# A change to a kernel

A Trainium2 kernel in Tile. Each change is traced through the code before it is run; then its result is given, and at the end why.

## The inputs

From the reference program:

~~~python
kernel_name = 'mk_decoder_preln_d1_seqx_r8_2d640b'
~~~

The reference program's inputs, by name, type and shape:

~~~text
x: float32 [8, 128, 512]
ctx_4096: float32 [8, 128, 512]
L0_attn_w_q: float32 [512, 4096]
L0_attn_w_k: float32 [512, 1024]
L0_attn_w_v: float32 [512, 1024]
L0_attn_w_o: float32 [4096, 512]
L0_ffn_gate_qweight: int32 [64, 1376]
L0_ffn_gate_scales: float16 [4, 1376]
L0_ffn_gate_zeros: int32 [4, 172]
L0_ffn_up_qweight: int32 [64, 1376]
L0_ffn_up_scales: float16 [4, 1376]
L0_ffn_up_zeros: int32 [4, 172]
L0_ffn_down_qweight: int32 [172, 512]
L0_ffn_down_scales: float16 [11, 512]
L0_ffn_down_zeros: int32 [11, 64]
~~~

## The kernel

This version passes the check below.

~~~python
from contextlib import ExitStack
import concourse.bass as bass
import concourse.tile as tile
from concourse import mybir
from concourse.masks import make_identity
from concourse._compat import with_exitstack
F32 = mybir.dt.float32
F32R = mybir.dt.float32r
F16 = mybir.dt.float16
BF16 = mybir.dt.bfloat16
I32 = mybir.dt.int32
I8 = mybir.dt.int8
AF = mybir.ActivationFunctionType
ALU = mybir.AluOpType
PSUM = bass.MemoryType.PSUM
P = 128
B = 8
H = 512
KT = 4
NG = 8
GH = 4
NH = 32
HB = 4
TH = 512
INTER = 1376
NFT = 11
EPS = 1e-5
SCALE = 128 ** -0.5
BIG = 3.0e38
NEG = -1.0e37
TINY = 1.0e-20
@with_exitstack
def tile_decoder(
    ctx: ExitStack,
    tc: tile.TileContext,
    x: bass.AP,
    cx: bass.AP,
    wq: bass.AP,
    wk: bass.AP,
    wv: bass.AP,
    wo: bass.AP,
    gq: bass.AP,
    gs: bass.AP,
    gz: bass.AP,
    uq: bass.AP,
    us: bass.AP,
    uz: bass.AP,
    dq: bass.AP,
    dsc: bass.AP,
    dz: bass.AP,
    out: bass.AP,
):
    nc = tc.nc
    def pool(name, bufs=1, **kw):
        return tc.alloc_tile_pool(name=name, bufs=bufs, **kw)
    const = pool("const")
    xres = pool("xres")
    small = pool("small", 4)
    nqp = pool("nq")
    ident = const.tile([P, P], F32, name="ident")
    make_identity(nc, ident)
    mask = const.tile([P, P], F32, name="mask")
    nc.gpsimd.memset(mask, 0.0)
    nc.gpsimd.affine_select(
        mask, mask, [[-1, P]], ALU.is_ge, NEG, base=0, channel_multiplier=1
    )
    mhalf = const.tile([P, 1], F32, name="mhalf")
    nc.vector.memset(mhalf, -0.5)
    sh = const.tile([P, 1], I32, name="sh")
    nc.gpsimd.iota(sh, [[0, 1]], base=0, channel_multiplier=1)
    nc.vector.tensor_scalar(sh, sh, 7, 2, ALU.bitwise_and, ALU.logical_shift_left)
    xr = [xres.tile([P, H], F32, name=f"xr{b}", tag=f"xr{b}") for b in range(B)]
    for b in range(B):
        nc.sync.dma_start(xr[b], x[b])
    def split(hi, lo, src, lo_eng=None):
        nc.scalar.copy(hi, src)
        (lo_eng or nc.vector).tensor_tensor(lo, src, hi.bitcast(F32), ALU.subtract)
    def mm3(ps, parts, start=True, stop=True):
        n = len(parts)
        for i, (lh, ll, rh, rl) in enumerate(parts):
            nc.tensor.matmul(ps, lh, rh, start=start and i == 0, stop=False)
            nc.tensor.matmul(ps, lh, rl, start=False, stop=False)
            nc.tensor.matmul(ps, ll, rh, start=False, stop=stop and i == n - 1)
    def layernorm(dst, src):
        st = small.tile([P, 6], F32, name="st", tag="st")
        mv = small.tile([P, 2], F32, name="mv", tag="mv")
        nc.vector.bn_stats(st, src)
        nc.vector.bn_aggr(mv, st)
        rs = small.tile([P, 1], F32, name="rs", tag="rs")
        nc.vector.tensor_scalar(rs, mv[:, 1:2], EPS, None, ALU.add)
        rstd = small.tile([P, 1], F32, name="rstd", tag="rstd")
        nc.gpsimd.tensor_tensor(rstd, rs, mhalf, ALU.pow)
        nc.vector.tensor_scalar(dst, src, mv[:, 0:1], rstd, ALU.subtract, ALU.mult)
    psum = pool("psum", space=PSUM)
    BANKS = {"j": 2, "s": 2, "t": 1, "a": 1, "o": 2}
    def bank(tag, shape, name):
        return psum.tile(shape, F32, name=name, tag=tag, bufs=BANKS[tag])
    work = pool("work", 2)
    vp = pool("v", 8)
    kp = pool("k", 2)
    wop = pool("wo", 5)
    qp = pool("q", 6)
    hp = pool("hT", side="right")
    wqp = pool("wq", 5, side="right")
    wkp = pool("wk", 1, side="right")
    wvp = pool("wv", 1, side="right")
    rawp = pool("raw", 4, side="right")
    hT = [
        [hp.tile([P, KT, TH], F32R, name=f"hT{p}{h}", tag=f"hT{p}{h}") for h in range(2)]
        for p in "hl"
    ]
    def prep(wpool, shape, src, name):
        raw = rawp.tile(shape, F32, name="raw", tag="raw")
        nc.sync.dma_start(raw, src)
        hi = wpool.tile(shape, F32R, name=name + "h", tag=name + "h")
        lo = wpool.tile(shape, F32R, name=name + "l", tag=name + "l")
        split(hi, lo, raw, nc.gpsimd)
        return hi, lo
    wq_t, wk_t, wv_t, wo_t = {}, {}, {}, {}
    q_t, k_t, v_t = {}, {}, {}
    def prep_wq(h):
        wq_t[h] = prep(
            wqp,
            [P, KT, P],
            wq[:, h * P : (h + 1) * P].rearrange("(kt p) d -> p kt d", p=P),
            "wq",
        )
    def prep_wk(g):
        wk_t[g] = prep(
            wkp,
            [P, KT, P],
            wk[:, g * P : (g + 1) * P].rearrange("(kt p) d -> p kt d", p=P),
            "wk",
        )
    def prep_wv(pr, i):
        wv_t[pr, i] = prep(
            wvp,
            [P, 2, 2 * P],
            wv[i * 2 * P : (i + 1) * 2 * P, pr * 2 * P : (pr + 1) * 2 * P].rearrange(
                "(kt p) d -> p kt d", p=P
            ),
            f"wv{i}",
        )
    def prep_wo(h):
        wo_t[h] = prep(wop, [P, H], wo[h * P : (h + 1) * P, :], "wo")
    def transpose4(src, tag):
        ps = bank(tag, [P, KT, P], "ps_x")
        for k in range(KT):
            nc.tensor.transpose(ps[:, k, :], src[:, k * P : (k + 1) * P], ident)
        return ps
    def load_h(b):
        half, bb = divmod(b, HB)
        h1 = work.tile([P, H], F32, name="h1", tag="s")
        layernorm(h1, xr[b])
        ps = transpose4(h1, "j")
        cs = slice(bb * P, (bb + 1) * P)
        split(hT[0][half][:, :, cs], hT[1][half][:, :, cs], ps)
    def proj_q(g, half, j):
        h = g * GH + j
        wh, wl = wq_t[h]
        ps = bank("j", [P, TH], "ps_q")
        mm3(
            ps,
            [
                (wh[:, k, :], wl[:, k, :], hT[0][half][:, k, :], hT[1][half][:, k, :])
                for k in range(KT)
            ],
        )
        qh = qp.tile([P, TH], F32R, name="qh", tag="qh")
        ql = qp.tile([P, TH], F32R, name="ql", tag="ql")
        split(qh, ql, ps)
        q_t[half, j] = qh, ql
    def proj_k(g, half):
        wh, wl = wk_t[g]
        ps = bank("j", [P, HB, P], "ps_k")
        mm3(
            ps.rearrange("p b t -> p (b t)"),
            [
                (wh[:, k, :], wl[:, k, :], hT[0][half][:, k, :], hT[1][half][:, k, :])
                for k in range(KT)
            ],
        )
        k2 = kp.tile([P, HB, 2, P], F32R, name="k2", tag="k2")
        split(k2[:, :, 0, :], k2[:, :, 1, :], ps)
        k_t[half] = k2
    def proj_v(pr, b):
        half, bb = divmod(b, HB)
        cs = slice(bb * P, (bb + 1) * P)
        ps = bank("j", [P, 2 * P], "ps_v")
        parts = []
        for k in range(KT):
            wh, wl = wv_t[pr, k // 2]
            parts.append(
                (
                    hT[0][half][:, k, cs],
                    hT[1][half][:, k, cs],
                    wh[:, k % 2, :],
                    wl[:, k % 2, :],
                )
            )
        mm3(ps, parts)
        vh = vp.tile([P, 2 * P], F32R, name="vh", tag="vh")
        vl = vp.tile([P, 2 * P], F32R, name="vl", tag="vl")
        split(vh, vl, ps)
        v_t[pr, b] = vh, vl
    def softmax_rows(s, psums, nheads, masked):
        negm = small.tile([P, nheads], F32, name="negm", tag="negm")
        sums = small.tile([P, nheads], F32, name="sums", tag="sums")
        rec = small.tile([P, nheads], F32, name="rec", tag="rec")
        j = 0
        for ps in psums:
            n = ps.shape[1]
            if masked:
                nc.vector.tensor_tensor(
                    s[:, j : j + n, :],
                    ps[:, :, P : 2 * P],
                    mask.unsqueeze(1).to_broadcast([P, n, P]),
                    ALU.add,
                )
            else:
                nc.scalar.copy(s[:, j : j + n, :], ps[:, :, P : 2 * P])
            for i in range(n):
                nc.vector.tensor_tensor_reduce(
                    s[:, j + i, :],
                    ps[:, i, 0:P],
                    s[:, j + i, :],
                    -SCALE,
                    BIG,
                    ALU.add,
                    ALU.min,
                    negm[:, j + i : j + i + 1],
                )
            j += n
        for i in range(nheads):
            nc.scalar.activation(
                s[:, i, :],
                s[:, i, :],
                AF.Exp,
                bias=negm[:, i : i + 1],
                scale=-1.0,
                accum_out=sums[:, i : i + 1],
            )
        nc.vector.reciprocal(rec, sums)
        nc.vector.tensor_tensor(
            s, s, rec.unsqueeze(2).to_broadcast([P, nheads, P]), ALU.mult
        )
    st_p = {}
    st_t = {}
    st_a = {}
    def att_s(g, b):
        half, bb = divmod(b, HB)
        k2 = k_t[half]
        cs = slice(bb * P, (bb + 1) * P)
        pss = []
        for jp in range(2):
            ps = bank("s", [P, 2, 2 * P], "ps_sc")
            for i in range(2):
                qh, ql = q_t[half, 2 * jp + i]
                rhs = k2[:, bb, :, :].rearrange("p a t -> p (a t)")
                nc.tensor.matmul(ps[:, i, :], qh[:, cs], rhs, start=True, stop=False)
                nc.tensor.matmul(ps[:, i, :], ql[:, cs], rhs, start=False, stop=True)
            pss.append(ps)
        s = work.tile([P, GH, P], F32, name="s", tag="s")
        softmax_rows(s, pss, GH, True)
        st_p[g, b] = s
    def att_t(g, b):
        pr = st_p.pop((g, b))
        ps = bank("t", [P, GH, P], "ps_pt")
        for j in range(GH):
            nc.tensor.transpose(ps[:, j, :], pr[:, j, :], ident)
        th = work.tile([P, GH * P], F32R, name="th", tag="th")
        tl = work.tile([P, GH * P], F32R, name="tl", tag="tl")
        split(th, tl, ps.rearrange("p a t -> p (a t)"))
        st_t[g, b] = th, tl
    def att_v(g, b):
        th, tl = st_t.pop((g, b))
        vh, vl = v_t[g // 2, b]
        cs = slice((g % 2) * P, (g % 2 + 1) * P)
        ps = bank("a", [P, GH * P], "ps_at")
        mm3(ps, [(vh[:, cs], vl[:, cs], th, tl)])
        ah = work.tile([P, GH * P], F32R, name="ah", tag="ah")
        al = work.tile([P, GH * P], F32R, name="al", tag="al")
        split(ah, al, ps)
        st_a[g, b] = ah, al
    def att_o(g, b):
        ah, al = st_a.pop((g, b))
        ps = bank("o", [P, H], "ps_o")
        parts = []
        for j in range(GH):
            wh, wl = wo_t[g * GH + j]
            js = slice(j * P, (j + 1) * P)
            parts.append((ah[:, js], al[:, js], wh, wl))
        mm3(ps, parts)
        nc.vector.tensor_tensor(xr[b], ps, xr[b], ALU.add)
    n8 = {
        "g": nqp.tile([P, KT, INTER], I8, name="n8g"),
        "u": nqp.tile([P, KT, INTER], I8, name="n8u"),
        "d": nqp.tile([P, NFT, H], I8, name="n8d"),
    }
    quant = {
        "g": (gq, gz, gs, KT, INTER),
        "u": (uq, uz, us, KT, INTER),
        "d": (dq, dz, dsc, NFT, H),
    }
    sT = {}
    rT = {}
    def col_scales(m):
        _, _, src, ngr, n = quant[m]
        nt = (n + P - 1) // P
        sT[m] = nqp.tile([P, nt, ngr], F32, name="sT" + m)
        nc.gpsimd.memset(sT[m], 1.0)
        for c0 in range(0, n, H):
            cw = min(n - c0, H)
            s16 = rawp.tile([P, 2 * H], F16, name="s16", tag="raw")
            nc.sync.dma_start(s16[:ngr, :cw], src[:, c0 : c0 + cw])
            s32 = rawp.tile([P, H], F32, name="s32", tag="raw")
            nc.vector.tensor_copy(s32[:ngr, :cw], s16[:ngr, :cw])
            for k in range(0, cw, P):
                w = min(P, cw - k)
                ps = bank("j", [P, 16], "ps_st")
                nc.tensor.transpose(ps[:w, :ngr], s32[:ngr, k : k + w], ident[:ngr, :ngr])
                nc.scalar.copy(sT[m][:w, (c0 + k) // P, :], ps[:w, :ngr])
        rT[m] = nqp.tile([P, nt, ngr], F32, name="rT" + m)
        nc.vector.tensor_scalar(rT[m], sT[m], 0.0, TINY, ALU.is_equal, ALU.mult)
        nc.vector.tensor_tensor(sT[m], sT[m], rT[m], ALU.add)
        nc.vector.reciprocal(rT[m], sT[m])
        nc.vector.tensor_tensor(
            rT[m][:, :, : ngr - 1], sT[m][:, :, : ngr - 1], rT[m][:, :, 1:], ALU.mult
        )
    def dequant(m, g, c0, c1):
        qsrc, zsrc, _, _, _ = quant[m]
        n = c1 - c0
        rows = min(16, qsrc.shape[0] - g * 16)
        p = rows * 8
        qr = rawp.tile([P, H], I32, name="qr", tag="raw")
        nc.sync.dma_start(
            qr[:p, :n],
            qsrc[g * 16 : g * 16 + rows, c0:c1]
            .rearrange("r n -> r () n")
            .to_broadcast([rows, 8, n]),
        )
        zw = rawp.tile([P, H // 8], I32, name="zw", tag="zw", bufs=2)
        nc.sync.dma_start(zw[:p, : n // 8], zsrc[g : g + 1, c0 // 8 : c1 // 8].to_broadcast([p, n // 8]))
        zi = rawp.tile([P, H // 8, 8], I32, name="zi", tag="zi", bufs=1)
        for e in range(8):
            nc.vector.tensor_scalar(
                zi[:p, : n // 8, e],
                zw[:p, : n // 8],
                4 * e,
                15,
                ALU.logical_shift_right,
                ALU.bitwise_and,
            )
        qi = rawp.tile([P, H], I32, name="qi", tag="qi", bufs=1)
        nc.vector.tensor_scalar(
            qi[:p, :n], qr[:p, :n], sh[:p], 15, ALU.logical_shift_right, ALU.bitwise_and
        )
        nc.vector.scalar_tensor_tensor(
            n8[m][:p, g, c0:c1],
            qi[:p, :n],
            -1.0,
            zi[:p, : n // 8, :].rearrange("p a e -> p (a e)"),
            ALU.add,
            ALU.subtract,
        )
    chunks = []
    for m in "gud":
        _, _, _, ngr, n = quant[m]
        for g in range(ngr):
            for c0 in range(0, n, H):
                chunks.append((m, g, c0, min(n, c0 + H)))
    prep_wk(0)
    for j in range(GH):
        prep_wq(j)
    for b in range(HB):
        load_h(b)
    prep_wv(0, 0)
    prep_wv(0, 1)
    proj_k(0, 0)
    for j in range(GH):
        proj_q(0, 0, j)
    for b in range(HB):
        proj_v(0, b)
    for b in range(HB, B):
        load_h(b)
    for j in range(GH):
        prep_wo(j)
    fl = {}
    xt = {"x": "j", "s": "s", "o": "o"}
    def x0(b):
        c = xa.tile([P, H], F32, name="c", tag="c")
        nc.sync.dma_start(c, cx[b])
        ch = xa.tile([P, H], F32R, name="ch", tag="ch", bufs=3)
        cl = xa.tile([P, H], F32R, name="cl", tag="cl", bufs=3)
        split(ch, cl, c, nc.gpsimd)
        psc = transpose4(c, xt["x"])
        c2 = xa.tile([P, KT, 2, P], F32R, name="c2", tag="c2")
        split(c2[:, :, 0, :], c2[:, :, 1, :], psc)
        fl["c", b] = ch, cl, c2
    def xA(b):
        h2 = xa.tile([P, H], F32, name="h2", tag="c")
        layernorm(h2, xr[b])
        psq = transpose4(h2, xt["x"])
        qh = xa.tile([P, KT, P], F32R, name="xqh", tag="xqh")
        ql = xa.tile([P, KT, P], F32R, name="xql", tag="xql", bufs=1)
        split(qh, ql, psq)
        fl["q", b] = qh, ql
    def xB(b):
        ch, cl, c2 = fl["c", b]
        qh, ql = fl.pop(("q", b))
        pss = bank(xt["s"], [P, 1, 2 * P], "ps_xs")
        for k in range(KT):
            rhs = c2[:, k, :, :].rearrange("p a t -> p (a t)")
            nc.tensor.matmul(pss[:, 0, :], qh[:, k, :], rhs, start=k == 0, stop=False)
            nc.tensor.matmul(pss[:, 0, :], ql[:, k, :], rhs, start=False, stop=k == KT - 1)
        s = xa.tile([P, 1, P], F32, name="xs", tag="xs")
        softmax_rows(s, [pss], 1, False)
        ph = xa.tile([P, P], F32R, name="xph", tag="xph")
        pl_ = xa.tile([P, P], F32R, name="xpl", tag="xpl")
        split(ph, pl_, s[:, 0, :])
        fl["p", b] = ph, pl_
    def xC(b):
        ch, cl, c2 = fl.pop(("c", b))
        ph, pl_ = fl.pop(("p", b))
        pso = bank(xt["o"], [P, H], "ps_xo")
        mm3(pso, [(ph, pl_, ch, cl)])
        nc.vector.tensor_tensor(xr[b], pso, xr[b], ALU.add)
    steps = [(g, b) for g in range(NG) for b in range(B)]
    att_s(0, 0)
    prev = None
    for i, (g, b) in enumerate(steps):
        half, bb = divmod(b, HB)
        if (g, b) == (NG - 1, HB):
            for pl in (rawp, wvp, wkp, wqp, hp):
                pl.release()
            ngu = pool("ngu", side="right", reuse_waits="tile")
            xa = pool("xa", 2, side="right", reuse_waits="tile")
            nf = {m: ngu.tile([P, KT, INTER], F32R, name="nf" + m) for m in "gu"}
        att_t(g, b)
        ng, nhalf = (g, 1) if half == 0 else (g + 1, 0)
        def proj_piece():
            if ng >= NG:
                return
            if bb == 0:
                proj_k(ng, nhalf)
            proj_q(ng, nhalf, bb)
            if ng % 2 == 0 and bb in (1, 2):
                for q in range(2):
                    proj_v(ng // 2, nhalf * HB + (bb - 1) * 2 + q)
        last = bb == HB - 1
        if i + 1 < len(steps) and not last:
            att_s(*steps[i + 1])
        if prev is not None:
            att_o(*prev)
        att_v(g, b)
        proj_piece()
        if i + 1 < len(steps) and last:
            att_s(*steps[i + 1])
        if half == 0 and g + 1 < NG:
            prep_wq((g + 1) * GH + bb)
            if bb == 1:
                prep_wk(g + 1)
            if g % 2 == 1 and bb in (2, 3):
                prep_wv((g + 1) // 2, bb - 2)
        if half == 1 and g + 1 < NG:
            prep_wo((g + 1) * GH + bb)
        if 8 <= i < 11:
            col_scales("gud"[i - 8])
        if i >= 12 and i - 12 < len(chunks):
            dequant(*chunks[i - 12])
        if g == NG - 1 and half == 1:
            x0(bb)
            xA(bb)
            if bb >= 1:
                xB(bb - 1)
            if bb >= 2:
                xC(bb - 2)
            for k in (2 * bb, 2 * bb + 1):
                m, gg = "gu"[k % 2], k // 2
                (nc.scalar.copy if k % 2 else nc.gpsimd.tensor_copy)(
                    nf[m][:, gg, :], n8[m][:, gg, :]
                )
        prev = (g, b)
    att_o(*prev)
    for pl in (qp, wop, kp, vp, work):
        pl.release()
    fw = pool("fw", reuse_waits="tile")
    fp = pool("fp", 2, reuse_waits="tile")
    h3 = {}
    def h3_load(b):
        half, bb = divmod(b, HB)
        if bb == 0:
            h3[half] = [
                fw.tile([P, KT, TH], F32R, name=f"h3{p}", tag=f"h3{p}", bufs=1) for p in "hl"
            ]
        t = fp.tile([P, H], F32, name="h3", tag="h3", bufs=1)
        layernorm(t, xr[b])
        ps = transpose4(t, "t")
        cs = slice(bb * P, (bb + 1) * P)
        split(h3[half][0][:, :, cs], h3[half][1][:, :, cs], ps)
    ring = ["j", "s", "o"]
    count = [0, 0]
    class Chain:
        def __init__(self, rounds, w, ratios, parts, finish):
            self.rounds, self.w, self.ratios = rounds, w, ratios
            self.parts, self.finish = parts, finish
        def emit(self, r):
            if r == 0:
                count[0] += 1
                self.ps = bank(ring[count[0] % 3], [P, TH], "ps_c")
            ps = self.ps[: self.w]
            lh, rh, rl = self.parts(r)
            nc.tensor.matmul(ps, lh, rh, start=r == 0, stop=False, skip_group_check=r > 0)
            nc.tensor.matmul(ps, lh, rl, start=False, stop=True, skip_group_check=r > 0)
            if r == self.rounds - 1:
                self.finish(ps)
                return
            sc = self.ratios[: self.w, r : r + 1]
            count[1] += 1
            if count[1] % 2:
                nc.scalar.activation(ps, ps, AF.Copy, scale=sc)
            else:
                nc.vector.tensor_scalar(ps, ps, sc, None, ALU.mult)
    sg_t = {}
    it_t = {}
    def gate_up(half, t, m):
        w = min(P, INTER - t * P)
        fs = slice(t * P, t * P + w)
        def parts(g):
            hh, hl = h3[half]
            return nf[m][:, g, fs], hh[:, g, :], hl[:, g, :]
        def finish(ps):
            sc = sT[m][:w, t, KT - 1 : KT]
            if m == "g":
                sg = fp.tile([P, TH], F32, name="sg", tag="sg")
                nc.scalar.activation(sg[:w], ps, AF.Silu, scale=sc)
                sg_t[half, t] = sg
                return
            sg = sg_t.pop((half, t))
            pr = fp.tile([P, TH], F32, name="pr", tag="pr")
            nc.vector.scalar_tensor_tensor(pr[:w], ps, sc, sg[:w], ALU.mult, ALU.mult)
            ih = fw.tile([P, TH], F32R, name="ih", tag="ih", bufs=NFT)
            il = fw.tile([P, TH], F32R, name="il", tag="il", bufs=NFT)
            split(ih[:w], il[:w], pr[:w], nc.gpsimd if t % 2 else nc.vector)
            it_t[half, t] = ih, il
        return Chain(KT, w, rT[m][:, t, :], parts, finish)
    nd_t = {}
    def down_w(half, g):
        w = min(P, INTER - g * P)
        t = fw.tile([P, H], F32R, name="nfd", tag="nfd", bufs=6)
        nc.gpsimd.tensor_copy(t[:w], n8["d"][:w, g, :])
        nd_t[half, g] = t
    def down(half, ct):
        cs = slice(ct * P, (ct + 1) * P)
        def parts(g):
            if (half, g) not in nd_t:
                down_w(half, g)
            w = min(P, INTER - g * P)
            ih, il = it_t[half, g]
            return nd_t[half, g][:w, cs], ih[:w], il[:w]
        def finish(ps):
            o = fp.tile([P, TH], F32, name="oT", tag="oT", bufs=4)
            sc = sT["d"][:, ct, NFT - 1 : NFT]
            if ct % 2:
                nc.scalar.activation(o, ps, AF.Copy, scale=sc)
            else:
                nc.vector.tensor_scalar(o, ps, sc, None, ALU.mult)
            pt = bank("t", [P, HB, P], "ps_f")
            for bb in range(HB):
                nc.tensor.transpose(pt[:, bb, :], o[:, bb * P : (bb + 1) * P], ident)
            o16 = fp.tile([P, HB, P], F16, name="o16", tag="o16")
            nc.scalar.copy(o16, pt)
            for bb in range(HB):
                b = half * HB + bb
                nc.vector.tensor_tensor(xr[b][:, cs], xr[b][:, cs], o16[:, bb, :], ALU.add)
                nc.sync.dma_start(out[b][:, cs], xr[b][:, cs])
        return Chain(NFT, P, rT["d"][:, ct, :], parts, finish)
    xt.update(x="t", s="a", o="a")
    xB(3)
    xC(2)
    x0(4)
    xA(4)
    h3_load(0)
    h3_load(1)
    xC(3)
    xB(4)
    x0(5)
    xA(5)
    h3_load(2)
    h3_load(3)
    NC = 2 * NFT
    events = []
    D0, G1 = NC, NC + NFT
    D1 = G1 + NC
    for half, (gs_, ds_) in enumerate([(0, D0), (G1, D1)]):
        for c in range(NC):
            ch = gate_up(half, c // 2, "gu"[c % 2])
            for r in range(KT):
                events.append((gs_ + c + r, 1, c, lambda ch=ch, r=r: ch.emit(r)))
        for ct in range(KT):
            ch = down(half, ct)
            for r in range(NFT):
                events.append((ds_ + ct + r, 1, NC + ct, lambda ch=ch, r=r: ch.emit(r)))
        for g in range(4):
            events.append((ds_ - 6 + g, 2, 0, lambda half=half, g=g: down_w(half, g)))
    xs = [
        lambda: (xC(4), xB(5)),
        lambda: (x0(6), xA(6)),
        lambda: (xC(5), xB(6)),
        lambda: (x0(7), xA(7)),
        lambda: (xC(6), xB(7)),
        lambda: xC(7),
    ]
    for k, f in enumerate(xs):
        events.append((2 * k + 1, 2, 1, f))
    for bb in range(HB):
        events.append((D0 + 3 + bb, 2, 1, lambda bb=bb: h3_load(HB + bb)))
    for e in sorted(events, key=lambda e: e[:3]):
        e[3]()
    for pl in (xa, ngu, fp, fw, psum, nqp, small, xres, const):
        pl.release()
_INS = [
    "x",
    "ctx_4096",
    "L0_attn_w_q",
    "L0_attn_w_k",
    "L0_attn_w_v",
    "L0_attn_w_o",
    "L0_ffn_gate_qweight",
    "L0_ffn_gate_scales",
    "L0_ffn_gate_zeros",
    "L0_ffn_up_qweight",
    "L0_ffn_up_scales",
    "L0_ffn_up_zeros",
    "L0_ffn_down_qweight",
    "L0_ffn_down_scales",
    "L0_ffn_down_zeros",
]
_OUTS = [((8, 128, 512), "float32")]
def kernel(**inputs):
    import numpy as _np
    import concourse.bacc as _bacc
    import concourse.tile as _tile
    from concourse import mybir as _mybir
    from concourse.bass_utils import run_bass_kernel_spmd as _run
    nc = _bacc.Bacc("TRN2", target_bir_lowering=False, num_devices=1)
    arrays, args = {}, []
    for name in _INS:
        a = _np.ascontiguousarray(inputs[name])
        arrays[f"in_{name}_dram"] = a
        args.append(
            nc.dram_tensor(
                f"in_{name}_dram", a.shape, _mybir.dt.from_np(a.dtype), kind="ExternalInput"
            ).ap()
        )
    for i, (shape, dtype) in enumerate(_OUTS):
        dt = _mybir.dt.from_np(_np.dtype(dtype))
        args.append(nc.dram_tensor(f"out_{i}_dram", shape, dt, kind="ExternalOutput").ap())
    with _tile.TileContext(nc, schedule_with_timeline_sim=True) as tc:
        tile_decoder(tc, *args)
    r = _run(nc, [arrays], core_ids=[0])
    got = tuple(r.results[0][f"out_{i}_dram"] for i in range(len(_OUTS)))
    return got[0]
~~~

## The check

Each version is built for the chip and then run in the instruction-level simulator with its race detector on. The run must end, and the outputs must be finite and agree with the reference within bounds. A version can fail by a data race, a semaphore race, a deadlock, NaN or inf, wrong values, a read of memory that it has not written, or a refusal by the build. The simulator fills memory that was never written with NaN and refuses most reads of bytes that still belong to an earlier tile. Tile gives a tile its slot at its first write; tiles of one tag take their slots in the order in which the code first writes them, while other ready work may be reordered; a deadlock over slots is found when the kernel is built. The race detector takes semaphore waits and drains, with what follows from them, as order. Queue order serves between TensorE's matmuls and transposes, except in the row-tile case below; on another engine it does not order a compute instruction's write after an earlier compute instruction's read, whatever the distance. It also counts as data races, when nothing orders them, two engines on one PSUM bank and 32-partition quadrant, reads included; two matmuls from different row tiles of one tiling mode into one bank and quadrant; and two Pool instructions in which different Q7 cores both read or both write the same 16 partitions, the cores being counted from each operand's start partition. A wait on an engine's compute instruction covers its earlier compute instructions. Most reads of SBUF or PSUM bytes last written under another tensor's name are refused, padding included.

## Change 1, to the kernel above

~~~diff
--- before.py
+++ after.py
@@ -29,6 +29,7 @@
 BIG = 3.0e38
 NEG = -1.0e37
 TINY = 1.0e-20
+WARM = 14
 @with_exitstack
 def tile_decoder(
     ctx: ExitStack,
@@ -70,8 +71,6 @@
     nc.gpsimd.iota(sh, [[0, 1]], base=0, channel_multiplier=1)
     nc.vector.tensor_scalar(sh, sh, 7, 2, ALU.bitwise_and, ALU.logical_shift_left)
     xr = [xres.tile([P, H], F32, name=f"xr{b}", tag=f"xr{b}") for b in range(B)]
-    for b in range(B):
-        nc.sync.dma_start(xr[b], x[b])
     def split(hi, lo, src, lo_eng=None):
         nc.scalar.copy(hi, src)
         (lo_eng or nc.vector).tensor_tensor(lo, src, hi.bitcast(F32), ALU.subtract)
@@ -81,7 +80,7 @@
             nc.tensor.matmul(ps, lh, rh, start=start and i == 0, stop=False)
             nc.tensor.matmul(ps, lh, rl, start=False, stop=False)
             nc.tensor.matmul(ps, ll, rh, start=False, stop=stop and i == n - 1)
-    def layernorm(dst, src):
+    def layernorm(dst, src, by_act=False):
         st = small.tile([P, 6], F32, name="st", tag="st")
         mv = small.tile([P, 2], F32, name="mv", tag="mv")
         nc.vector.bn_stats(st, src)
@@ -90,7 +89,12 @@
         nc.vector.tensor_scalar(rs, mv[:, 1:2], EPS, None, ALU.add)
         rstd = small.tile([P, 1], F32, name="rstd", tag="rstd")
         nc.gpsimd.tensor_tensor(rstd, rs, mhalf, ALU.pow)
-        nc.vector.tensor_scalar(dst, src, mv[:, 0:1], rstd, ALU.subtract, ALU.mult)
+        if by_act:
+            nmr = small.tile([P, 1], F32, name="nmr", tag="nmr")
+            nc.vector.tensor_scalar(nmr, mv[:, 0:1], rstd, -1.0, ALU.mult, ALU.mult)
+            nc.scalar.activation(dst, src, AF.Identity, bias=nmr, scale=rstd)
+        else:
+            nc.vector.tensor_scalar(dst, src, mv[:, 0:1], rstd, ALU.subtract, ALU.mult)
     psum = pool("psum", space=PSUM)
     BANKS = {"j": 2, "s": 2, "t": 1, "a": 1, "o": 2}
     def bank(tag, shape, name):
@@ -109,21 +113,22 @@
         [hp.tile([P, KT, TH], F32R, name=f"hT{p}{h}", tag=f"hT{p}{h}") for h in range(2)]
         for p in "hl"
     ]
-    def prep(wpool, shape, src, name):
+    def prep(wpool, shape, src, name, lo_eng=None):
         raw = rawp.tile(shape, F32, name="raw", tag="raw")
         nc.sync.dma_start(raw, src)
         hi = wpool.tile(shape, F32R, name=name + "h", tag=name + "h")
         lo = wpool.tile(shape, F32R, name=name + "l", tag=name + "l")
-        split(hi, lo, raw, nc.gpsimd)
+        split(hi, lo, raw, lo_eng or nc.gpsimd)
         return hi, lo
     wq_t, wk_t, wv_t, wo_t = {}, {}, {}, {}
     q_t, k_t, v_t = {}, {}, {}
-    def prep_wq(h):
+    def prep_wq(h, lo_eng=None):
         wq_t[h] = prep(
             wqp,
             [P, KT, P],
             wq[:, h * P : (h + 1) * P].rearrange("(kt p) d -> p kt d", p=P),
             "wq",
+            lo_eng,
         )
     def prep_wk(g):
         wk_t[g] = prep(
@@ -148,41 +153,40 @@
         for k in range(KT):
             nc.tensor.transpose(ps[:, k, :], src[:, k * P : (k + 1) * P], ident)
         return ps
-    def load_h(b):
+    def load_h(b, tag="s", by_act=False):
         half, bb = divmod(b, HB)
-        h1 = work.tile([P, H], F32, name="h1", tag="s")
-        layernorm(h1, xr[b])
+        h1 = work.tile([P, H], F32, name="h1", tag=tag)
+        layernorm(h1, xr[b], by_act)
         ps = transpose4(h1, "j")
         cs = slice(bb * P, (bb + 1) * P)
         split(hT[0][half][:, :, cs], hT[1][half][:, :, cs], ps)
-    def proj_q(g, half, j):
-        h = g * GH + j
-        wh, wl = wq_t[h]
-        ps = bank("j", [P, TH], "ps_q")
+    def proj(ps, w, half, cs):
+        wh, wl = w
         mm3(
             ps,
             [
-                (wh[:, k, :], wl[:, k, :], hT[0][half][:, k, :], hT[1][half][:, k, :])
+                (wh[:, k, :], wl[:, k, :], hT[0][half][:, k, cs], hT[1][half][:, k, cs])
                 for k in range(KT)
             ],
         )
+    def proj_q(g, half, j, pieces=(slice(0, TH),)):
+        ps = bank("j", [P, TH], "ps_q")
         qh = qp.tile([P, TH], F32R, name="qh", tag="qh")
         ql = qp.tile([P, TH], F32R, name="ql", tag="ql")
-        split(qh, ql, ps)
         q_t[half, j] = qh, ql
-    def proj_k(g, half):
-        wh, wl = wk_t[g]
+        for cs in pieces:
+            proj(ps[:, cs], wq_t[g * GH + j], half, cs)
+            split(qh[:, cs], ql[:, cs], ps[:, cs])
+            yield
+    def proj_k(g, half, pieces=((0, HB),)):
         ps = bank("j", [P, HB, P], "ps_k")
-        mm3(
-            ps.rearrange("p b t -> p (b t)"),
-            [
-                (wh[:, k, :], wl[:, k, :], hT[0][half][:, k, :], hT[1][half][:, k, :])
-                for k in range(KT)
-            ],
-        )
         k2 = kp.tile([P, HB, 2, P], F32R, name="k2", tag="k2")
-        split(k2[:, :, 0, :], k2[:, :, 1, :], ps)
         k_t[half] = k2
+        for b0, b1 in pieces:
+            cs = slice(b0 * P, b1 * P)
+            proj(ps[:, b0:b1, :].rearrange("p b t -> p (b t)"), wk_t[g], half, cs)
+            split(k2[:, b0:b1, 0, :], k2[:, b0:b1, 1, :], ps[:, b0:b1, :])
+            yield
     def proj_v(pr, b):
         half, bb = divmod(b, HB)
         cs = slice(bb * P, (bb + 1) * P)
@@ -244,6 +248,9 @@
         nc.vector.tensor_tensor(
             s, s, rec.unsqueeze(2).to_broadcast([P, nheads, P]), ALU.mult
         )
+    def run(gen):
+        for _ in gen:
+            pass
     st_p = {}
     st_t = {}
     st_a = {}
@@ -369,16 +376,38 @@
         for g in range(ngr):
             for c0 in range(0, n, H):
                 chunks.append((m, g, c0, min(n, c0 + H)))
+    warm = const.tile([P, TH], BF16, name="warm")
+    nc.vector.memset(warm, 0.0)
+    ps = bank("a", [P, TH], "ps_w")
+    for _ in range(WARM):
+        nc.tensor.matmul(ps, warm[:, :P], warm, start=True, stop=True)
+    def load_x(b):
+        nc.sync.dma_start(xr[b], x[b])
+    load_x(0)
+    load_x(1)
     prep_wk(0)
-    for j in range(GH):
-        prep_wq(j)
-    for b in range(HB):
-        load_h(b)
+    load_x(2)
+    load_x(3)
+    prep_wq(0)
+    kgen = proj_k(0, 0, ((0, 2), (2, 4)))
+    qgen = proj_q(0, 0, 0, (slice(0, 2 * P), slice(2 * P, 4 * P)))
+    load_h(0, "s", True)
+    load_h(1, "th", True)
+    next(kgen)
+    next(qgen)
+    prep_wq(1, nc.vector)
+    load_h(2, "ah", True)
+    load_h(3, "tl", True)
+    next(kgen)
+    next(qgen)
+    prep_wq(2)
+    prep_wq(3, nc.vector)
     prep_wv(0, 0)
     prep_wv(0, 1)
-    proj_k(0, 0)
-    for j in range(GH):
-        proj_q(0, 0, j)
+    for j in range(1, GH):
+        run(proj_q(0, 0, j))
+    for b in range(HB, B):
+        load_x(b)
     for b in range(HB):
         proj_v(0, b)
     for b in range(HB, B):
@@ -386,12 +415,12 @@
     for j in range(GH):
         prep_wo(j)
     fl = {}
-    xt = {"x": "j", "s": "s", "o": "o"}
+    xt = {"x": "j", "s": "j", "o": "j"}
     def x0(b):
         c = xa.tile([P, H], F32, name="c", tag="c")
         nc.sync.dma_start(c, cx[b])
-        ch = xa.tile([P, H], F32R, name="ch", tag="ch", bufs=3)
-        cl = xa.tile([P, H], F32R, name="cl", tag="cl", bufs=3)
+        ch = xa.tile([P, H], F32R, name="ch", tag="ch")
+        cl = xa.tile([P, H], F32R, name="cl", tag="cl")
         split(ch, cl, c, nc.gpsimd)
         psc = transpose4(c, xt["x"])
         c2 = xa.tile([P, KT, 2, P], F32R, name="c2", tag="c2")
@@ -425,25 +454,52 @@
         pso = bank(xt["o"], [P, H], "ps_xo")
         mm3(pso, [(ph, pl_, ch, cl)])
         nc.vector.tensor_tensor(xr[b], pso, xr[b], ALU.add)
+    free = [
+        i
+        for i in range(8, 62)
+        if not ((i // 4) % 4 in (0, 3) and i % 4 in (1, 2))
+    ]
+    chunk_steps = free[: len(chunks)]
+    nf = {}
+    def nf_load(m, t):
+        w = min(P, INTER - t * P)
+        if t < 5:
+            nf[m, t] = wqp.tile(
+                [P, KT, P], F32R, name="nf", tag={"g": "wqh", "u": "wql"}[m]
+            )
+        else:
+            nf[m, t] = fw.tile([P, KT, P], F32R, name="nf", tag="nf", bufs=12)
+        eng = nc.gpsimd.tensor_copy if t < 5 or m == "g" else nc.scalar.copy
+        eng(nf[m, t][:, :, :w], n8[m][:, :, t * P : t * P + w])
+    h3 = {}
+    def h3_load(b, tag="j"):
+        half, bb = divmod(b, HB)
+        if bb == 0:
+            h3[half] = [
+                hp.tile([P, KT, TH], F32R, name=f"h3{p}", tag=f"hT{p}{half}") for p in "hl"
+            ]
+        t = xa.tile([P, H], F32, name="h3", tag="c") if half == 0 else fp.tile([P, H], F32, name="h3", tag="h3", bufs=1)
+        layernorm(t, xr[b])
+        ps = transpose4(t, tag)
+        cs = slice(bb * P, (bb + 1) * P)
+        split(h3[half][0][:, :, cs], h3[half][1][:, :, cs], ps)
     steps = [(g, b) for g in range(NG) for b in range(B)]
     att_s(0, 0)
     prev = None
     for i, (g, b) in enumerate(steps):
         half, bb = divmod(b, HB)
-        if (g, b) == (NG - 1, HB):
-            for pl in (rawp, wvp, wkp, wqp, hp):
+        if (g, b) == (NG - 1, 1):
+            for pl in (rawp, wvp, wkp):
                 pl.release()
-            ngu = pool("ngu", side="right", reuse_waits="tile")
             xa = pool("xa", 2, side="right", reuse_waits="tile")
-            nf = {m: ngu.tile([P, KT, INTER], F32R, name="nf" + m) for m in "gu"}
         att_t(g, b)
         ng, nhalf = (g, 1) if half == 0 else (g + 1, 0)
         def proj_piece():
             if ng >= NG:
                 return
             if bb == 0:
-                proj_k(ng, nhalf)
-            proj_q(ng, nhalf, bb)
+                run(proj_k(ng, nhalf))
+            run(proj_q(ng, nhalf, bb))
             if ng % 2 == 0 and bb in (1, 2):
                 for q in range(2):
                     proj_v(ng // 2, nhalf * HB + (bb - 1) * 2 + q)
@@ -460,44 +516,33 @@
             prep_wq((g + 1) * GH + bb)
             if bb == 1:
                 prep_wk(g + 1)
-            if g % 2 == 1 and bb in (2, 3):
-                prep_wv((g + 1) // 2, bb - 2)
         if half == 1 and g + 1 < NG:
             prep_wo((g + 1) * GH + bb)
-        if 8 <= i < 11:
-            col_scales("gud"[i - 8])
-        if i >= 12 and i - 12 < len(chunks):
-            dequant(*chunks[i - 12])
-        if g == NG - 1 and half == 1:
-            x0(bb)
-            xA(bb)
-            if bb >= 1:
-                xB(bb - 1)
-            if bb >= 2:
-                xC(bb - 2)
-            for k in (2 * bb, 2 * bb + 1):
-                m, gg = "gu"[k % 2], k // 2
-                (nc.scalar.copy if k % 2 else nc.gpsimd.tensor_copy)(
-                    nf[m][:, gg, :], n8[m][:, gg, :]
-                )
+        if g % 2 == 0 and half == 1 and bb >= 2 and g + 2 < NG:
+            prep_wv(g // 2 + 1, bb - 2)
+        if 3 <= i < 6:
+            col_scales("gud"[i - 3])
+        if i in chunk_steps:
+            dequant(*chunks[chunk_steps.index(i)])
+        if g == NG - 1:
+            if 1 <= b:
+                x0(b - 1)
+                xA(b - 1)
+            if 2 <= b:
+                xB(b - 2)
+            if 3 <= b:
+                xC(b - 3)
+            if 4 <= b:
+                h3_load(b - 4)
+            if b < 5:
+                for m in "gu":
+                    nf_load(m, b)
         prev = (g, b)
     att_o(*prev)
     for pl in (qp, wop, kp, vp, work):
         pl.release()
     fw = pool("fw", reuse_waits="tile")
     fp = pool("fp", 2, reuse_waits="tile")
-    h3 = {}
-    def h3_load(b):
-        half, bb = divmod(b, HB)
-        if bb == 0:
-            h3[half] = [
-                fw.tile([P, KT, TH], F32R, name=f"h3{p}", tag=f"h3{p}", bufs=1) for p in "hl"
-            ]
-        t = fp.tile([P, H], F32, name="h3", tag="h3", bufs=1)
-        layernorm(t, xr[b])
-        ps = transpose4(t, "t")
-        cs = slice(bb * P, (bb + 1) * P)
-        split(h3[half][0][:, :, cs], h3[half][1][:, :, cs], ps)
     ring = ["j", "s", "o"]
     count = [0, 0]
     class Chain:
@@ -525,10 +570,9 @@
     it_t = {}
     def gate_up(half, t, m):
         w = min(P, INTER - t * P)
-        fs = slice(t * P, t * P + w)
         def parts(g):
             hh, hl = h3[half]
-            return nf[m][:, g, fs], hh[:, g, :], hl[:, g, :]
+            return nf[m, t][:, g, :w], hh[:, g, :], hl[:, g, :]
         def finish(ps):
             sc = sT[m][:w, t, KT - 1 : KT]
             if m == "g":
@@ -547,7 +591,7 @@
     nd_t = {}
     def down_w(half, g):
         w = min(P, INTER - g * P)
-        t = fw.tile([P, H], F32R, name="nfd", tag="nfd", bufs=6)
+        t = late[0].tile([P, H], F32R, name="nfd", tag="nfd", bufs=6)
         nc.gpsimd.tensor_copy(t[:w], n8["d"][:w, g, :])
         nd_t[half, g] = t
     def down(half, ct):
@@ -559,7 +603,7 @@
             ih, il = it_t[half, g]
             return nd_t[half, g][:w, cs], ih[:w], il[:w]
         def finish(ps):
-            o = fp.tile([P, TH], F32, name="oT", tag="oT", bufs=4)
+            o = late[0].tile([P, TH], F32, name="oT", tag="oT", bufs=4)
             sc = sT["d"][:, ct, NFT - 1 : NFT]
             if ct % 2:
                 nc.scalar.activation(o, ps, AF.Copy, scale=sc)
@@ -568,7 +612,7 @@
             pt = bank("t", [P, HB, P], "ps_f")
             for bb in range(HB):
                 nc.tensor.transpose(pt[:, bb, :], o[:, bb * P : (bb + 1) * P], ident)
-            o16 = fp.tile([P, HB, P], F16, name="o16", tag="o16")
+            o16 = late[0].tile([P, HB, P], F16, name="o16", tag="o16", bufs=2)
             nc.scalar.copy(o16, pt)
             for bb in range(HB):
                 b = half * HB + bb
@@ -576,18 +620,10 @@
                 nc.sync.dma_start(out[b][:, cs], xr[b][:, cs])
         return Chain(NFT, P, rT["d"][:, ct, :], parts, finish)
     xt.update(x="t", s="a", o="a")
-    xB(3)
-    xC(2)
-    x0(4)
-    xA(4)
-    h3_load(0)
-    h3_load(1)
-    xC(3)
-    xB(4)
-    x0(5)
-    xA(5)
-    h3_load(2)
-    h3_load(3)
+    late = []
+    def free_xa():
+        xa.release()
+        late.append(pool("late", side="right", reuse_waits="tile"))
     NC = 2 * NFT
     events = []
     D0, G1 = NC, NC + NFT
@@ -604,20 +640,22 @@
         for g in range(4):
             events.append((ds_ - 6 + g, 2, 0, lambda half=half, g=g: down_w(half, g)))
     xs = [
-        lambda: (xC(4), xB(5)),
-        lambda: (x0(6), xA(6)),
-        lambda: (xC(5), xB(6)),
-        lambda: (x0(7), xA(7)),
-        lambda: (xC(6), xB(7)),
+        lambda: (x0(7), xA(7), xB(6)),
+        lambda: (xC(5), xB(7)),
+        lambda: xC(6),
         lambda: xC(7),
+        free_xa,
     ]
     for k, f in enumerate(xs):
-        events.append((2 * k + 1, 2, 1, f))
+        events.append((k, 0, 1, f))
     for bb in range(HB):
-        events.append((D0 + 3 + bb, 2, 1, lambda bb=bb: h3_load(HB + bb)))
+        events.append((D0 - 8 + 2 * bb, 2, 1, lambda bb=bb: h3_load(HB + bb, "t")))
+    for t in range(5, NFT):
+        for k, m in enumerate("gu"):
+            events.append((2 * (t - 5) + k, 2, 0, lambda m=m, t=t: nf_load(m, t)))
     for e in sorted(events, key=lambda e: e[:3]):
         e[3]()
-    for pl in (xa, ngu, fp, fw, psum, nqp, small, xres, const):
+    for pl in (late[0], wqp, hp, fp, fw, psum, nqp, small, xres, const):
         pl.release()
 _INS = [
     "x",
~~~

### Trace

1. The hunks, in the diff's order.
- `WARM = 14` is new. The `xr[b]` loads move into `load_x`.
- `layernorm` gains `by_act`, with tile `nmr` and an ACT Identity.
- `prep` and `prep_wq` gain `lo_eng`.
- `load_h` gains a work tag (`s`, `th`, `ah`, `tl`); its PSUM tag stays `"j"`.
- `proj_q` and `proj_k` become generators over column pieces of one `"j"` bank.
- The prologue adds warm matmuls in bank `"a"` and interleaves `kgen` and `qgen` with `load_h`.
- `xt` becomes all `"j"`; `ch` and `cl` drop from 3 buffers to 2.
- `nf` becomes per-tile, in `wqp` slots for t < 5 and in `fw` (12) above that. `h3` reuses the `hT` tags.
- `rawp`, `wvp` and `wkp` are released at (7, 1), where `xa` opens. `prep_wv`, `col_scales`, the first `dequant` steps and the cross steps move earlier.
- The tail's `nfd`, `oT` and `o16` go to pool `late`, opened after `xa.release()`.

2. `warm` is [128, 512] BF16 in SBUF, written whole by `nc.vector.memset(warm, 0.0)` before any matmul. `ps_w` is 512 fp32, one bank, tag `"a"`. All 14 matmuls have `start=True` and sit on one engine with one row tile. Nobody reads `ps_w`, and the next `"a"` user starts its own group. Harmless.

3. `by_act`: `nmr` = mean · rstd · −1, with two [P,1] fp32 scalars or immediates. The Trainium skill's ScalarE page gives `func(scale*in+bias)`, so Identity yields (x − mean) · rstd. The value is right, and `nmr` and `rstd` are written beforehand.

4. Work tags for `h1`: each is [P,512] at 4 bytes, the same as `th`, `tl` and `ah`. Each is transposed once and released before attention reuses it.

5. Do the PSUM slots in the prologue suffice? `BANKS = {"j": 2, ...}`, and all tags together use 2+2+1+1+2 = 8 banks. First writes of tag `"j"`, in code order:
 - `load_h(0)`: `ps = transpose4(h1, "j")`, slot 0. Released after its split into `hT` columns 0:128.
 - `load_h(1)`: slot 1. Released after its split into columns 128:256.
 - `next(kgen)`: `ps = bank("j", [P, HB, P], "ps_k")`. Piece (0,2) runs 12 matmuls over `cs = slice(0, 256)`, is split into `k2[:, 0:2]`, then `yield`. This takes one slot.
 - `next(qgen)`: `ps = bank("j", [P, TH], "ps_q")`. Piece 0:256, split, `yield`. This takes the other slot.
 - `load_h(2, "ah", True)`: `transpose4(h1, "j")` needs a third live `"j"` bank.

6. Can `ps_k` or `ps_q` be free by then? A tile's release depends on all its accessors. `ps_k` has the later accessors of piece (2,4): `proj(ps[:, b0:b1, :]...)` and its split, emitted by the second `next(kgen)`. `ps_q` has piece `slice(2 * P, 4 * P)` from the second `next(qgen)`. Both are emitted after `load_h(3)`, so neither bank is released after its first half.

7. Can the second pieces run ahead of `load_h(2)`? Piece (2,4) reads `hT[0][half][:, k, cs]` with `cs = slice(256, 512)`. Those bytes are written by `split(hT[0][half][:, :, cs], ...)` in `load_h(2)` and `load_h(3)`, out of the very `ps_x` that has no slot. The reads come later in code order, so they are true read-after-write dependences. The cycle is `ps_x`(2) → release of `ps_k` or `ps_q` → piece 2 → `hT` columns 256:384 → `ps_x`(2). Reordering of ready work does not help, because every remaining member of the cycle is unready. Tag order does not help either, since `ps_k` and `ps_q` are first written before `ps_x`(2). Both inputs of the first pieces (`wk_t[0]`, `wq_t[0]`, columns 0:256) are available, so both banks are really taken. The idle `"s"` and `"o"` banks belong to other tags. This is a slot deadlock on every schedule.

8. The remaining places. Dequant steps: there are 12+12+11 = 35 chunks. Blocks of four steps from i=8 give 4, 2, 2, 4, 4, 2, 2, 4, 4, 2, 2, 4 free steps, so the 35th is i=54, before `rawp` closes at i=57. The g and u chunks (24) end by i=39, before `nf_load` at i=56.

9. `nf` in `wqp`: five slots per tag. At i=56 `nf[g,0]` takes the slot of head 27, last read at i=51. `nf[g,1]` at i=57 takes head 28's, last read at i=56. `nf[g,4]` at i=60 takes head 31's, read at i=59. Each is free.

10. `ch` with 2 buffers: in iteration b, `x0(b-1)` precedes `xC(b-3)`, so `ch(b-1)` waits on a later-emitted reader. `xC(b-3)` needs only `ph(b-3)`, its own `ch` and a `"j"` bank. Psc is released through `c2`, whose older slot was freed by `xB(b-3)`. `ql` with one buffer waits for `xB(b-2)`, whose bank comes from psc. No cycle forms here.

11. `h3` in the `hT` tags: half 0's last reader is `proj_q(7,0,3)` at i=55, and `h3_load(0)` is at i=60. Half 1's last reader is at i=59, and its `h3` is written at event 14. Events: `x0(7)` at 0, `xC(7)` at 3, `free_xa` at 4, all before the first `late` use.

12. Space at (7,1), in bytes.
 - Left: const 2112, xres 16384, small 1024, nq 17792, work 20480, v 16384, k 8192, wo 20480, q 24576, together 127424.
 - Right: hp 32768, wq 20480, xa 29696, together 82944.
 - The sum is 210368, against the about 208 KiB that the Trainium skill's SBUF page calls usable on trn2. It fits by about 2,500.

13. Weighing: values, operands, space and the later slots show no fault. The certain fault is the prologue, where two half-finished projection tiles hold both `"j"` banks while `load_h(2)` needs one to feed their second halves. It arises in slot allocation during the build, before any simulated instruction. The forecast is a deadlock found by the build.

Verdict before the run: it deadlocks (chance of passing: 4 in 100).

### Result

The version deadlocked.

~~~text
DeadlockException: Deadlock detected!
Tile zi_1644 (needed by I-1645, InstTensorScalarPtr from kernel.py::353) is waiting for a slot of tag 'zi' (without tag= or offset=, a tile's tag is its name) of pool 'raw' (bufs=1); all of that tag's slots are held by zi_1542.
Tile zw_1834 (needed by I-1835, InstDMACopy from kernel.py::350) is waiting for a slot of tag 'zw' (without tag= or offset=, a tile's tag is its name) of pool 'raw' (bufs=2); all of that tag's slots are held by zw_1642, zw_1738.
Tile ps_x_252 (needed by I-253, InstMatmult from kernel.py::154) is waiting for a slot of tag 'j' of pool 'psum' (bufs=2); all of that tag's slots are held by ps_k_201, ps_q_217.
Tile h1_487 (needed by I-496, InstTensorScalarPtr from kernel.py::97) is waiting for a slot of tag 's' of pool 'work' (bufs=2); all of that tag's slots are held by h1_453, h1_470.
Tile wqh_763 (needed by I-765, InstTensorCopy from kernel.py::75) is waiting for a slot of tag 'wqh' (without tag= or offset=, a tile's tag is its name) of pool 'wq' (bufs=5); all of that tag's slots are held by wqh_159, wqh_236, wqh_308, wqh_314, wqh_649.
Tile wkh_769 (needed by I-771, InstTensorCopy from kernel.py::75) is waiting for a slot of tag 'wkh' (without tag= or offset=, a tile's tag is its name) of pool 'wk' (bufs=1); all of that tag's slots are held by wkh_151.
Tile s16_969 (needed by I-970, InstDMACopy from kernel.py::322) is waiting for a slot of tag 'raw' of pool 'raw' (bufs=4); all of that tag's slots are held by raw_761, raw_767, raw_881, raw_961.
If the tiles on a line above must be live at the same time, raise bufs= for their tag or give some of them another tag.
  line 697, in kernel: with _tile.TileContext(nc, schedule_with_timeline_sim=True) as tc:
~~~

## Why change 1 failed

Another version passed the same check. Against the failing version:

~~~diff
--- before.py
+++ after.py
@@ -157,7 +157,7 @@
         half, bb = divmod(b, HB)
         h1 = work.tile([P, H], F32, name="h1", tag=tag)
         layernorm(h1, xr[b], by_act)
-        ps = transpose4(h1, "j")
+        ps = transpose4(h1, "o")
         cs = slice(bb * P, (bb + 1) * P)
         split(hT[0][half][:, :, cs], hT[1][half][:, :, cs], ps)
     def proj(ps, w, half, cs):
@@ -525,13 +525,13 @@
         if i in chunk_steps:
             dequant(*chunks[chunk_steps.index(i)])
         if g == NG - 1:
+            if 3 <= b:
+                xC(b - 3)
+            if 2 <= b:
+                xB(b - 2)
             if 1 <= b:
                 x0(b - 1)
                 xA(b - 1)
-            if 2 <= b:
-                xB(b - 2)
-            if 3 <= b:
-                xC(b - 3)
             if 4 <= b:
                 h3_load(b - 4)
             if b < 5:
@@ -640,9 +640,8 @@
         for g in range(4):
             events.append((ds_ - 6 + g, 2, 0, lambda half=half, g=g: down_w(half, g)))
     xs = [
-        lambda: (x0(7), xA(7), xB(6)),
-        lambda: (xC(5), xB(7)),
-        lambda: xC(6),
+        lambda: (xC(5), xB(6), x0(7), xA(7)),
+        lambda: (xC(6), xB(7)),
         lambda: xC(7),
         free_xa,
     ]
~~~

The message names the blocked tile: `ps_x_252` waits for tag `j` (`bufs=2`), held by `ps_k_201` and `ps_q_217`. Both projections became generators that allocate one `"j"` bank, compute one piece and `yield`. The prologue calls `next(kgen)` and `next(qgen)` after `load_h(1, "th", True)`, so each bank still has a later accessor, the second piece. `load_h(2, "ah", True)` then asks for a third `"j"` bank through `transpose4(h1, "j")`. The second pieces read `hT` columns 256:512, which only `load_h(2)` and `load_h(3)` write. Thus `ps_x` waits for `ps_k` and `ps_q`, whose last accessors wait for the data of that same `ps_x`. The deciding rule is that a slot is freed only after all accessors of its tile. The other waiting tiles in the message (`h1_487`, `wqh_763`, `wkh_769`, `s16_969`, and the `zi` and `zw` tiles) are likely downstream of this cycle.

In the original kernel the same `transpose4(h1, "j")` was safe, because the four `load_h` calls of half 0 preceded `proj_k(0, 0)`, and each projection finished its bank in one call.

The repair line `ps = transpose4(h1, "o")` puts the transposes on two banks that nothing holds across the yields. It breaks the cycle and is a cure. No buffer count was raised. The version that passed also reorders `xC`, `xB`, `x0` and `xA` in the last group and in `xs`; those lines come long after the prologue and do not touch this wait, and the run does not show whether they were needed.

On a chip. The build stops while the instructions are being ordered, so no program exists and nothing reaches a chip.

The trace in hindsight. The forecast was right. Steps 5 to 7 decided it: two live projection banks, then `load_h(2)` needing a third, with second pieces that read its output. The message names exactly those holders. Recounted and confirmed: 12 matmuls per piece, 35 chunks ending at i=54, and 127424 + 82944 = 210368 bytes, which leaves about 2,500. The result does not test steps 8 to 11 as a running program, among them "No cycle forms here" in step 10, which rests on reasoning from the code alone.

To carry over. When a function that holds a PSUM tile is split by `yield`, count the tiles of that tag still owing accesses at each yield, and check whether work between the yields needs another slot of the tag to produce what the remaining pieces read.
